# A change to a kernel

A Trainium2 kernel in raw Bass. Each change is traced through the code before it is run; then its result is given, and at the end why.

## The inputs

From the reference program:

~~~python
kernel_name = 'mk_gnn_resnorm_d4_gnn_r32_5c7e2c'
~~~

The reference program's inputs, by name, type and shape:

~~~text
x: float32 [3125, 96]
src: int32 [103125]
dst: int32 [103125]
edge_attr_96: float32 [103125, 96]
edge_weight: float32 [103125]
L0_gnn_weight: float32 [96, 96]
L0_gnn_bias: float32 [96]
L1_gnn_W1: float32 [96, 96]
L1_gnn_b1: float32 [96]
L1_gnn_W2: float32 [96, 96]
L1_gnn_b2: float32 [96]
L1_gnn_W3: float32 [96, 96]
L1_gnn_b3: float32 [96]
L2_gnn_W1: float32 [96, 96]
L2_gnn_b1: float32 [96]
L2_gnn_W2: float32 [96, 96]
L2_gnn_b2: float32 [96]
L2_gnn_gn1_w: float32 [96]
L2_gnn_gn1_b: float32 [96]
L2_gnn_gn1_a: float32 [96]
L2_gnn_gn2_w: float32 [96]
L2_gnn_gn2_b: float32 [96]
L2_gnn_gn2_a: float32 [96]
L3_gnn_Wq: float32 [96, 96]
L3_gnn_bq: float32 [96]
L3_gnn_Wk: float32 [96, 96]
L3_gnn_bk: float32 [96]
L3_gnn_We: float32 [96, 96]
L3_gnn_be: float32 [96]
L3_gnn_Wv: float32 [96, 96]
L3_gnn_bv: float32 [96]
~~~

## The kernel

This version passes the check below. Parts that the changes do not touch are left out, as marked.

~~~python
from contextlib import ExitStack
import numpy as np
import concourse.bass as bass
from concourse import mybir
F32 = mybir.dt.float32
BF16 = mybir.dt.bfloat16
I32 = mybir.dt.int32
ALU = mybir.AluOpType
ACT = mybir.ActivationFunctionType
AX = mybir.AxisListType
P = 128
HALF_P = P // 2
N = 3125
D = 96
E = 103125
HEADS = 8
# ... lines 17 to 21 left out
BANK = 512
NB = -(-N // BANK)
BLOCKS = [(b * BANK, min(N, (b + 1) * BANK)) for b in range(NB)]
HALF = (NB // 2) * BANK
PB = 5
G = 8
NG = -(-E // (P * G))
ET = NG * G
EPAD = ET * P
# ... lines 31 to 35 left out
PLACES = NT * WINDOW
# ... lines 37 to 41 left out
Q4 = 4
SPAN_Q = 32
QPARTS = 3
Q_LANES = QPARTS * SPAN_Q
NQ = ET // Q4
SLOTS = 8
ROUNDS = NQ // SLOTS
ROWW = D + HEADS
NACC = 2
Q_ROWS = NPAD + P
# ... lines 52 to 54 left out
assert NG % 2 == 1 and NT % 5 == 0 and NQ - SLOTS * ROUNDS == 2 and CELLS < 1 << 24
assert PLACES <= 256 and NT * REACH <= BANK and LANES * NT == N and LANES + 2 < P and (NPAIR + HALF_ROUND - 1) // ROUND == NT and (NT - 1) % SLOTS_B == 0
class Phase:
# ... lines 58 to 65 left out
    def ps(self, name, shape):
        return self.stack.enter_context(self.nc.psum_tensor(f"{self.name}_{name}", shape, F32))
# ... lines 68 to 70 left out
def node_major(psum):
    return psum[:, 0:PB * BANK].rearrange("p (b c) -> p b c", c=BANK)[:, :, 0:PB * D]
# ... lines 73 to 80 left out
def node_cols(t):
    return (t // PB) * BANK + (t % PB) * D
# ... lines 83 to 86 left out
def reaches(step, n):
    return not isinstance(step, int) or step >= n
def later(i, s, n):
    return i + (s + n) // SLOTS, (s + n) % SLOTS
def build_adjacency(nc, key, dst_i, w_cols, src_flat, dst_flat, key_dram, dstf_dram, adj):
    ctx = ExitStack()
    with ctx:
        mem = Phase(nc, ctx, "build_adjacency")
# ... lines 95 to 106 left out
        before = mem.sb("before", [P, P], BF16)
# ... lines 108 to 115 left out
        sums = [mem.ps(f"sums{s}", [P, G, 5]) for s in range(2)]
# ... lines 117 to 131 left out
        def _(sp):
# ... lines 133 to 143 left out
            with sp.Fori(1, NG // 2) as i:
# ... lines 145 to 150 left out
        def _(act):
# ... lines 152 to 154 left out
            with act.Fori(0, NT) as t:
# ... lines 156 to 160 left out
        def _(pool):
# ... lines 162 to 180 left out
            with pool.Fori(0, NG // 2) as i:
# ... lines 182 to 186 left out
        def _(pe):
# ... lines 188 to 208 left out
            with pe.Fori(0, NG // 2) as i:
# ... lines 210 to 212 left out
        def _(dve):
# ... lines 214 to 267 left out
            with dve.Fori(0, NG // 2 - 1) as i:
# ... lines 269 to 295 left out
        last = nc.vector.tensor_scalar(out[:, t, :], x[:, t, :], mean[:, t:t + 1], sd[:, t:t + 1], ALU.subtract, ALU.mult)
    return last
def first_pass(nc, x_nm, adj, adj_count, adj_weight, x, agg):
    ctx = ExitStack()
    with ctx:
        mem = Phase(nc, ctx, "first_pass")
# ... lines 302 to 308 left out
        acc = mem.ps("acc", [P, NB * BANK])
# ... lines 310 to 323 left out
        def _(sp):
# ... lines 325 to 327 left out
            def store(t, s):
                sp.wait_ge(counts_ready, t + 1)
                sp.dma_start(count_rows[bass.ds(t, 1)].squeeze(0), count[:, s]).then_inc(stored[s], 16)
                sp.wait_ge(weights_ready, t + 1)
                sp.dma_start(weight_rows[bass.ds(t, 1)].squeeze(0), weight[:, s]).then_inc(stored[s], 16)
            load(0, 0)
            load(1, 1)
            with sp.Fori(0, NT // 2 - 1) as i:
                for s in range(2):
                    store(2 * i + s, s)
                    load(2 * i + s + 2, s)
            store(NT - 3, 0)
            load(NT - 1, 0)
            store(NT - 2, 1)
            store(NT - 1, 0)
# ... lines 343 to 345 left out
        def _(act):
# ... lines 347 to 356 left out
            with act.Fori(1, NT // 2) as i:
# ... lines 358 to 363 left out
        def _(pe):
# ... lines 365 to 375 left out
            with pe.Fori(1, NT // 2) as i:
# ... lines 377 to 380 left out
        def _(dve):
# ... lines 382 to 404 left out
            with dve.Fori(1, NT // 2) as i:
# ... lines 406 to 410 left out
def add_edges(nc, key, dst_f, ring_col, in_reach, parts, hi_f, strip, x_lanes, ident, ci, x, w_blocks, c_blocks, last_stored):
    ctx = ExitStack()
    with ctx:
        mem = Phase(nc, ctx, "add_edges")
        counts = mem.sb("counts", [P, NT, P], BF16)
        hot_lo = [mem.sb(f"hot_lo{s}", [P, 4, G, P], BF16) for s in range(2)]
        hot = [mem.sb(f"hot{s}", [P, G, PLACES], BF16) for s in range(2)]
# ... lines 418 to 430 left out
        ps_four = [mem.ps(f"ps_four{s}", [P, 2, BANK]) for s in range(2)]
        ps_odeg = mem.ps("ps_odeg", [P, NT + 1])
# ... lines 433 to 463 left out
        def rounds(eng, body, apart):
# ... lines 465 to 467 left out
            if apart < LAST_ROUND:
                with eng.Fori(apart, LAST_ROUND) as r:
# ... lines 470 to 473 left out
        def is_last(g):
            return isinstance(g, int) and g == NG - 1
# ... lines 476 to 514 left out
        def _(act):
# ... lines 516 to 527 left out
            def convert(r, n):
                if n == 0:
                    act.wait_ge(block_done, r - 1)
                    if reaches(r, 3):
# ... lines 532 to 536 left out
            def body(r, batches):
                for k in batches:
                    g, s = 4 * r - 2 + k, k % 2
                    act.wait_ge(lo_ready, g + 1)
                    for j in range(G):
# ... lines 542 to 544 left out
                        if j % 2 == 1:
                            done.then_inc(parts_ready, 1)
                            u = 4 * k + j // 2
                            if u in CONVERT_AT and reaches(r, 2):
# ... lines 549 to 555 left out
        def _(pe):
# ... lines 557 to 564 left out
            def body(r, batches):
                for k in batches:
                    g, s = 4 * r - 2 + k, k % 2
                    at = spots(g)
                    for u in range(2):
                        q = 2 * g + u
                        pe.wait_ge(hot_ready, q + 1)
                        if reaches(q, 2):
# ... lines 573 to 576 left out
                        for m in range(Q4):
# ... lines 578 to 581 left out
                            nc.tensor.matmul(cells[:, 0], hot_lo[s][:, 0, e, :], hot[s][:, e, :], start=False, stop=m == Q4 - 1)
                            last = nc.tensor.matmul(ps_odeg[:], hot_lo[s][:, 0, e, :], hot_hi[s][:, e, :],
                                                    start=isinstance(g, int) and g == 0 and e == 0, stop=is_last(g) and e == G - 1)
                            if is_last(g) and e == G - 1:
                                last.then_inc(odeg_ps, 1)
                            for part in range(3):
                                last = nc.tensor.matmul(cells[:, 1], hot_lo[s][:, 1 + part, e, :], hot[s][:, e, :],
# ... lines 589 to 592 left out
        def _(dve):
# ... lines 594 to 615 left out
            def places(g, s, half):
# ... lines 617 to 619 left out
                nc.vector.tensor_tensor(pairs(hot[s][:, half * m:(half + 1) * m, :], n), row, table, ALU.is_equal).then_inc(hot_ready, 1)
# ... lines 621 to 636 left out
            def add(q, u, at):
                cells = strip[:, :, :, bass.ds(at, REACH)]
                if reaches(q, 1):
                    dve.wait_ge(added, q)
                dve.wait_ge(multiplied, q + 1)
                nc.vector.tensor_tensor(cells, cells, ps_four[u][:, :, 0:NT * REACH].rearrange("p c (t n) -> p c t n", n=REACH),
                                        ALU.add).then_inc(added, 1)
# ... lines 644 to 649 left out
            def body(r, batches):
                if r < 2:
                    dve.wait_ge(strip_clear, r + 1)
                if reaches(r, 3):
                    dve.wait_ge(heads_clear, 2 * (r - 2))
                    dve.wait_ge(overlap_clear, (r - 3) // SLOTS_B + 1)
                if reaches(r, 4):
                    dve.wait_ge(tails_clear, 2 * (r - 3))
                ats = columns(4 * r - 2 + batches[0], 2 * len(batches))
                for k in batches:
# ... lines 660 to 662 left out
                    closes = k == 0 and reaches(r, 2)
# ... lines 664 to 706 left out
            dve.wait_ge(added, NQ)
# ... lines 708 to 712 left out
def graph_layers(nc, w_blocks, c_blocks, weights, rows, columns, kvq_w, kvq_b, kv_dram, q3_dram, ident, ci, x, eps, last_stored):
# ... lines 714 to 720 left out
    with ctx:
        mem = Phase(nc, ctx, "graph_layers")
# ... lines 723 to 760 left out
        acc = [mem.ps(f"acc{s}", [P, BANK]) for s in range(2)]
        turn = [mem.ps(f"turn{s}", [P, BANK]) for s in range(2)]
        prod = [mem.ps(f"prod{s}", [P, BANK]) for s in range(2)]
        deg = [mem.ps(f"deg{s}", [P, BANK]) for s in range(2)]
# ... lines 765 to 896 left out
        def _(act):
# ... lines 898 to 911 left out
            def deviation(b):
                act.wait_ge(var_ready, b + 1)
                nc.scalar.activation(sd[:], mv[:, 1:2], ACT.Sqrt, bias=eps[:, 0:1]).then_inc(sd_ready, 1)
# ... lines 915 to 928 left out
            for k in range(PASSES):
                for b in range(NT):
# ... lines 931 to 939 left out
                    if k == 0:
                        if b > 0:
                            deviation(b - 1)
# ... lines 943 to 947 left out
                        if b == NT - 1:
                            deviation(b)
# ... lines 950 to 956 left out
                    elif k > 3:
                        act.wait_ge(prod_done, j + 1)
                        nc.scalar.copy(feat[k % 2][:, nodes(b)], prod[j % 2][0:D, 0:L]).then_inc(prod_copied, 1)
# ... lines 960 to 991 left out
        def _(pe):
# ... lines 993 to 998 left out
            def product(j):
# ... lines 1000 to 1008 left out
                out = prod[j % 2]
# ... lines 1010 to 1042 left out
            for j in range(JOBS):
# ... lines 1044 to 1072 left out
                if b == NT - 1 and k > 3:
# ... lines 1074 to 1085 left out
                    def out_turn(c):
# ... lines 1087 to 1090 left out
                        for u in range(PB):
                            into = acc[c % 2][0:D, u * L:(u + 1) * L] if u < 4 else prod[c % 2][0:D, 0:L]
# ... lines 1093 to 1114 left out
        def _(dve):
# ... lines 1116 to 1175 left out
            def normalise(j, n):
                b = j % NT
                a = y[j % 2]
                nc.vector.bn_stats(st[0:L], a[0:L])
                dve.drain()
                nc.vector.bn_aggr(mv[0:L], st[0:L])
                dve.drain()
                dve.sem_inc(var_ready, 1)
                dve.wait_ge(sd_ready, n + 1)
                nc.vector.reciprocal(sd[0:L], sd[0:L])
                dve.drain()
                nc.vector.tensor_scalar(x[0:L, b, :], a[0:L], mv[0:L, 0:1], sd[0:L], ALU.subtract, ALU.mult).then_inc(x_ready, 1)
            def finish(j):
                k, b = divmod(j, NT)
                dve.wait_ge(prod_done, j + 1)
                out = prod[j % 2][0:L, 0:D]
                if k == 0:
                    nc.vector.tensor_tensor(y[j % 2][0:L], out, x[0:L, b, :], ALU.add).then_inc(prod_read, 1)
                    dve.drain()
                    normalise(j, b)
# ... lines 1196 to 1203 left out
                normalise(j, NT + b)
# ... lines 1205 to 1283 left out
            def xT_copy(c):
                dve.wait_ge(out_turned, c + 1)
                at = (PB * c + 4) * L
                nc.vector.tensor_copy(xT[0:D, at:at + L], prod[c % 2][0:D, 0:L]).then_inc(xT_dve, 1)
# ... lines 1288 to 1332 left out
def first_layer_out(nc, ws, biases, ident, adj_weight, x, agg, w_deg, eps):
    ctx = ExitStack()
    with ctx:
        mem = Phase(nc, ctx, "first_layer_out")
# ... lines 1337 to 1348 left out
        acc = mem.ps("acc", [P, NB * BANK])
        small = mem.ps("small", [P, NT, 2])
# ... lines 1351 to 1441 left out
def convolutions(nc, adj_count, adj_weight, weights, rows, columns, ident, x, w_deg, eps):
    W_PASSES, C_PASSES = 3, 2
    SLOTS = PB
    NG_READY = NT // PB
    ctx = ExitStack()
    with ctx:
        mem = Phase(nc, ctx, "convolutions")
# ... lines 1449 to 1457 left out
        zero = mem.sb("zero2", [P, BANK], BF16)
# ... lines 1459 to 1466 left out
        acc = mem.ps("acc2", [P, NB * BANK])
# ... lines 1468 to 1485 left out
        turned_read = mem.sem("turned_read")
# ... lines 1487 to 1492 left out
        def _(sp):
# ... lines 1494 to 1504 left out
            for k in range(PASSES):
                with sp.Fori(1 if k == 0 else 0, NT // SLOTS) as i:
# ... lines 1507 to 1510 left out
        def _(act):
            act.wait_ge(dis_max, 1)
            nc.scalar.activation(dis[:], dis[:], ACT.Sqrt).then_inc(dis_sqrt, 1)
            for k in range(PASSES):
                def hand_over(i):
                    act.wait_ge(g_ready, NG_READY * k + i + 1)
                    for j in range(SLOTS):
                        if not (k == 0 and isinstance(i, int)):
# ... lines 1519 to 1521 left out
                with act.Fori(1, NT // SLOTS) as i:
# ... lines 1523 to 1537 left out
        def _(pe):
# ... lines 1539 to 1541 left out
            for k in range(PASSES):
                if products:
                    pe.wait_ge(product_read, min(products, W_PASSES))
                if turns:
                    pe.wait_ge(turned_read, turns)
                for lo, hi in BLOCKS:
                    nc.tensor.matmul(acc[0:D, lo:hi], zero[:, 0:D], zero[:, 0:hi - lo], start=True, stop=False)
                with pe.Fori(0, NT // SLOTS) as i:
# ... lines 1550 to 1585 left out
        def _(dve):
# ... lines 1587 to 1601 left out
            for k in range(PASSES):
                dve.wait_ge(sums_ready, k + 1)
                nc.vector.tensor_copy(agg[:, HALF:N], acc[0:D, HALF:N]).then_inc(agg_ready, 1)
                if k < W_PASSES:
                    def tiles(tile, b):
                        return tile[:, PB * b:PB * (b + 1), :]
                    def scale(b):
                        dve.wait_ge(product_ps, NT // PB * k + b + 1)
                        done = nc.vector.tensor_tensor(tiles(tmp, b), acc[:, b * BANK:b * BANK + PB * D].rearrange("p (j d) -> p j d", d=D),
# ... lines 1611 to 1630 left out
                    if k == W_PASSES - 1:
# ... lines 1632 to 1635 left out
                        nc.vector.tensor_copy(xT[:], acc[0:D, 0:NPAD]).then_inc(turned_read, 1)
# ... lines 1637 to 1668 left out
                if n == 0:
                    nc.vector.tensor_copy(xT[:, 0:N], agg[:, 0:N])
                    dve.wait_ge(turned_ps, 2)
                    nc.vector.tensor_copy(by_bank(g), node_major(acc)).then_inc(turned_read, 1)
                    dve.drain()
                    dve.sem_inc(g_ready, NG_READY)
                else:
                    dve.wait_ge(turned_ps, 3)
                    nc.vector.tensor_copy(by_bank(tmp), node_major(acc)).then_inc(turned_read, 1)
# ... lines 1678 to 1682 left out
def examine_edges(nc, src_i, dst_i, dst_cols, src_cols, dst_flat, w_cols, dstf_dram, key, dst_f, rel, minus_node, first_node,
                  in_reach, is_sorted, parts, hi_f, ring_col, strip, ident, eps):
    ctx = ExitStack()
    with ctx:
        mem = Phase(nc, ctx, "examine_edges")
# ... lines 1688 to 1695 left out
        steps = mem.sb("steps", [P, NQ])
# ... lines 1697 to 1702 left out
        turn = mem.sb("turn", [1, NQ])
        start = mem.sb("start", [1, NQ])
# ... lines 1705 to 1708 left out
        ps_first = mem.ps("ps_first", [P, 2 * BANK])
        ps_out = mem.ps("ps_out", [1, 4])
# ... lines 1711 to 1780 left out
        def _(pe):
            pe.wait_ge(dst_ready, 1)
            nc.tensor.matmul(ps_first[:, 0:BANK], ones[0:1, :], dst_f[0:1, 0:BANK], start=True, stop=True)
            nc.tensor.matmul(ps_first[:, BANK:ET], ones[0:1, :], dst_f[0:1, BANK:ET], start=True, stop=True).then_inc(first_ps, 1)
# ... lines 1785 to 1787 left out
        def _(dve):
# ... lines 1789 to 1824 left out
            nc.vector.tensor_tensor(by_four(reach[:]), by_four(ps_first[:, 0:ET]), steps[:].unsqueeze(2).broadcast_to((P, NQ, Q4)), ALU.subtract)
            nc.vector.tensor_tensor(by_four(rel[:]), by_four(dst_f[:]), steps[:].unsqueeze(2).broadcast_to((P, NQ, Q4)), ALU.subtract)
# ... lines 1827 to 1835 left out
            nc.vector.tensor_scalar(outside[:, 3:4], least[:], 0.0, None, ALU.is_lt).then_inc(outside_ready, 1)
            dve.wait_ge(src_ready, 1)
            nc.vector.tensor_scalar(hi_f[:], key[:], 1.0 / LANES, -0.496, ALU.mult, ALU.add)
            dve.wait_ge(out_ps, 1)
            nc.vector.reduce_sum(verdict[:], ps_out[:], axis=AX.X)
            dve.drain()
            nc.vector.tensor_scalar(is_sorted[:], verdict[:], 0.5, None, ALU.is_lt)
            nc.vector.tensor_scalar(hi_f[:], hi_f[:], 12582912.0, None, ALU.add)
def attention_tables(nc, kvq_w, kvq_b, kv_dram, q_dram, ident, x):
    ctx = ExitStack()
    with ctx:
        mem = Phase(nc, ctx, "attention_tables")
        xT = mem.sb("axT", [D + 1, NPAD])
        wkvq = mem.sb("awkvq", [D + 1, 3 * D])
        kvq = mem.sb("akvq", [P, NT, 3 * D])
        zero = mem.sb("tzero", [P, D])
        acc = mem.ps("acc3", [P, 4 * BANK])
        loaded = mem.sem("loaded")
        ones_ready = mem.sem("ones_ready")
        xT_ps = mem.sem("xT_ps")
        xT_ready = mem.sem("xT_ready")
        kvq_ps = mem.sem("kvq_ps")
        kvq_read = [mem.sem("kvq_read_act"), mem.sem("kvq_read_dve")]
        tables_stored = mem.sem("tables_stored")
        block = ctx.enter_context(nc.Block())
        H = 4 * BANK // P
        @block.sync
        def _(sp):
            sp.dma_start(wkvq[0:D, :], kvq_w).then_inc(loaded, 16)
            sp.dma_start(wkvq[D:D + 1, :], kvq_b).then_inc(loaded, 16)
            sp.wait_ge(ones_ready, 1)
            sp.dma_start(q_dram[NPAD:Q_ROWS, :], zero[:]).then_inc(tables_stored, 16)
            sp.wait_ge(kvq_read[0], NT // 2 + 1)
            sp.wait_ge(kvq_read[1], NT // 2)
            sp.dma_start(kv_dram.rearrange("(t p) c -> p t c", p=P), kvq[:, :, 0:2 * D]).then_inc(tables_stored, 16)
            sp.dma_start(q_dram[0:NPAD, :].rearrange("(t p) c -> p t c", p=P), kvq[:, :, 2 * D:3 * D]).then_inc(tables_stored, 16)
            sp.wait_ge(tables_stored, 48)
        @block.scalar
        def _(act):
            act.wait_ge(xT_ps, 1)
            nc.scalar.copy(xT[0:D, 0:H * P], acc[0:D, 0:H * P]).then_inc(xT_ready, 1)
            act.wait_ge(xT_ps, 2)
            nc.scalar.copy(xT[0:D, H * P:NPAD], acc[0:D, 0:NPAD - H * P]).then_inc(xT_ready, 1)
            for t in range(0, NT, 2):
                act.wait_ge(kvq_ps, t + 1)
                at = (t % 4) * BANK
                nc.scalar.copy(kvq[:, t, :], acc[:, at:at + 3 * D]).then_inc(kvq_read[0], 1)
        @block.tensor
        def _(pe):
            for t in range(NT):
                if t == H:
                    last.then_inc(xT_ps, 1)
                    pe.wait_ge(xT_ready, 1)
                at = t % H * P
                last = nc.tensor.transpose(acc[0:D, at:at + P], x[:, t, :], ident[:])
            last.then_inc(xT_ps, 1)
            pe.wait_ge(xT_ready, 2)
            pe.wait_ge(ones_ready, 1)
            pe.wait_ge(loaded, 32)
            for t in range(NT):
                if t >= 4:
                    pe.wait_ge(kvq_read[t % 2], t // 2 - 1)
                at = (t % 4) * BANK
                nc.tensor.matmul(acc[:, at:at + 3 * D], xT[:, t * P:(t + 1) * P], wkvq[:], start=True, stop=True).then_inc(kvq_ps, 1)
        @block.vector
        def _(dve):
            nc.vector.memset(zero[:], 0.0)
            nc.vector.memset(xT[D:D + 1, :], 1.0).then_inc(ones_ready, 1)
            for t in range(1, NT, 2):
                dve.wait_ge(kvq_ps, t + 1)
# ... lines 1906 to 1911 stand in the diff
        iota_i = mem.sb("viota_i", [P, SPAN_Q], I32)
        iota = mem.sb("viota", [P, SPAN_Q])
        wes = mem.sb("vwe", [D + 1, D])
        attr = mem.sb("vattr", [D + 1, SLOTS, Q4 * P])
        drow = mem.sb("vdrow", [Q_LANES, SLOTS, Q4 * P])
        q_rows = mem.sb("q_rows", [Q_LANES, SLOTS, D], BF16)
        hot = [mem.sb(f"hot{s}", [P, Q4, SPAN_Q]) for s in range(SLOTS)]
        hot_T = [mem.sb(f"hot_T{s}", [Q_LANES, Q4, P], BF16) for s in range(SLOTS)]
        far = [mem.sb(f"far{s}", [Q_LANES, Q4 * P]) for s in range(2)]
        one = mem.sb("one", [P, 1])
        src4 = [mem.sb(f"vsrc4_{s}", [P, Q4], I32) for s in range(SLOTS)]
        kv = [mem.sb(f"vkv{s}", [P, Q4, 2 * D]) for s in range(SLOTS)]
        prod = mem.sb("vprod", [P, Q4, D])
        score = mem.sb("vscore", [P, Q4, HEADS])
        msg = [mem.sb(f"vmsg{s}", [P, Q4, ROWW]) for s in range(SLOTS)]
        sums_T = mem.sb("sums_T", [ROWW, Q_ROWS])
        tile_T = mem.sb("tile_T", [ROWW, LANES])
        z = mem.sb("z", [P, HEADS])
        res = mem.sb("res", [P, D])
# ... lines 1931 to 1940 stand in the diff
        one_ready = mem.sem("one_ready")
        edges_landed = [mem.sem(f"edges_landed{s}") for s in range(SLOTS)]
        src_ready = mem.sem("src_ready")
        kv_landed = [mem.sem(f"kv_landed{s}") for s in range(SLOTS)]
        hot_ready = mem.sem("hot_ready")
        far_ready = mem.sem("far_ready")
        hot_T_ready = mem.sem("hot_T_ready")
        eq_ready = mem.sem("eq_ready")
        clip_ready = mem.sem("clip_ready")
        exp_ready = mem.sem("exp_ready")
        msg_ready = mem.sem("msg_ready")
        sums_ready = mem.sem("sums_ready")
        sums_added = mem.sem("sums_added")
        turned_ps = mem.sem("turned_ps")
        turned_read = mem.sem("turned_read")
        tile_ready = mem.sem("tile_ready")
        var_ready = mem.sem("var_ready")
        sd_ready = mem.sem("sd_ready")
        out_ready = mem.sem("out_ready")
        out_stored = mem.sem("out_stored")
        past_waits = mem.sem("past_waits")
# ... lines 1962 to 1967 stand in the diff
            sp.dma_start(wes[:], we).then_inc(loaded, 16)
            sp.wait_ge(ones_ready, 1)
            q3_rows = q3_dram.rearrange("n (k c) -> (n k) c", k=QPARTS)
            def load(i, s):
                q = SLOTS * i + s
                if reaches(q, SLOTS):
                    sp.wait_ge(far_ready, q - SLOTS + 1)
                    sp.wait_ge(eq_ready, q - SLOTS + 1)
                sp.dma_start(attr[0:D, s, :], attr_T[:, bass.ds(q * (Q4 * P), Q4 * P)]).then_inc(edges_landed[s], 16)
                sp.dma_start(drow[:, s, :], dstf_dram[bass.ds(q * (Q4 * P), Q4 * P)].partition_broadcast(Q_LANES)).then_inc(edges_landed[s], 16)
                at = sp.value_load(first_node[0:1, bass.ds(q, 1)], min_val=0, max_val=N)
                sp.dma_start(q_rows[:, s, :], q3_rows[bass.ds(at * QPARTS, Q_LANES), :]).then_inc(edges_landed[s], 16)
            def store(t):
                sp.wait_ge(out_ready, t + 1)
                sp.dma_start(out[bass.ds(t * L, L), :], x[0:L, bass.ds(t, 1), :].squeeze(1)).then_inc(out_stored, 16)
            for i in range(3):
# ... lines 1984 to 1992 stand in the diff
                store(t)
            sp.wait_ge(out_stored, 16 * NT)
        @block.gpsimd
        def _(pool):
            nc.gpsimd.iota(iota_i[:], pattern=[[1, SPAN_Q]], base=0, channel_multiplier=0).then_inc(iota_ready, 1)
            def gather(i, s):
                q = SLOTS * i + s
                pool.wait_ge(src_ready, q + 1)
                if reaches(q, SLOTS):
                    pool.wait_ge(msg_ready, q - SLOTS + 1)
                pool.sem_inc(past_waits, 1)
                for k in range(Q4):
                    nc.gpsimd.indirect_dma_start(
                        out=kv[s][:, k, :], out_offset=None, in_=kv_dram,
                        in_offset=bass.IndirectOffsetOnAxis(ap=src4[s][:, k:k + 1], axis=0)).then_inc(kv_landed[s], 16)
            for s in range(SLOTS):
                gather(0, s)
            with pool.Fori(1, ROUNDS) as i:
                for s in range(SLOTS):
                    gather(i, s)
            for s in range(NQ - SLOTS * ROUNDS):
                gather(ROUNDS, s)
        @block.scalar
        def _(act):
            def indices(i, s):
                q = SLOTS * i + s
                if reaches(q, SLOTS):
                    act.wait_ge(kv_landed[s], 16 * Q4 * i)
                nc.scalar.activation(src4[s][:], src_i[:, bass.ds(q * Q4, Q4)], ACT.Copy).then_inc(src_ready, 1)
            def turned_hot(i, s):
                q = SLOTS * i + s
                act.wait_ge(edges_landed[s], 48 * (i + 1))
                nc.scalar.activation(far[s % 2][:], drow[:, s, :], ACT.Abs, bias=minus_node[0:Q_LANES, bass.ds(q, 1)]).then_inc(far_ready, 1)
                act.wait_ge(far_ready, q + 1)
                if reaches(q, SLOTS):
                    act.wait_ge(eq_ready, q - SLOTS + 1)
                nc.scalar.activation(hot_T[s][:].rearrange("p k e -> p (k e)"), far[s % 2][:], ACT.Relu, scale=-1.0,
                                     bias=one[0:Q_LANES]).then_inc(hot_T_ready, 1)
            def weigh(i, s):
                act.wait_ge(clip_ready, SLOTS * i + s + 1)
                nc.scalar.activation(msg[s][:, :, D:ROWW], score[:], ACT.Exp,
                                     scale=1.0 / float(np.sqrt(np.float32(HD)))).then_inc(exp_ready, 1)
            def deviation(t):
                act.wait_ge(var_ready, t + 1)
                nc.scalar.activation(sd[0:L], mv[0:L, 1:2], ACT.Sqrt, bias=eps[0:L, 0:1]).then_inc(sd_ready, 1)
            def take_tile(t, groups):
                act.wait_ge(sums_added, groups)
                if reaches(t, 1):
                    act.wait_ge(turned_ps, t)
                nc.scalar.activation(tile_T[:], sums_T[:, bass.ds(t * L, L)], ACT.Copy).then_inc(tile_ready, 1)
# ... lines 2043 to 2075 stand in the diff
        def _(pe):
            pe.wait_ge(loaded, 16)
            def edges(i, s):
# ... lines 2079 to 2090 stand in the diff
                pe.wait_ge(msg_ready, q + 1)
# ... lines 2092 to 2121 stand in the diff
        def _(dve):
            nc.vector.memset(one[:], 1.0).then_inc(one_ready, 1)
            nc.vector.memset(attr[D:D + 1, :, :], 1.0).then_inc(ones_ready, 1)
            nc.vector.memset(sums_T[:], 0.0)
            dve.wait_ge(iota_ready, 1)
            nc.vector.tensor_copy(iota[:], iota_i[:])
            dve.drain()
            def prepare(i, s):
                q = SLOTS * i + s
                if reaches(q, SLOTS):
                    dve.wait_ge(sums_ready, q - SLOTS + 1)
                nc.vector.tensor_tensor(hot[s][:], iota[:].unsqueeze(1).broadcast_to((P, Q4, SPAN_Q)),
                                        rel[:, bass.ds(q * Q4, Q4)].unsqueeze(2).broadcast_to((P, Q4, SPAN_Q)),
                                        ALU.is_equal).then_inc(hot_ready, 1)
            def attend(i, s):
# ... lines 2137 to 2145 stand in the diff
                nc.vector.tensor_scalar(score[:], score[:], CLIP, -CLIP, ALU.min, ALU.max).then_inc(clip_ready, 1)
            def weigh(i, s):
                dve.wait_ge(exp_ready, SLOTS * i + s + 1)
                nc.vector.tensor_tensor(msg[s][:, :, 0:D].rearrange("p k (h c) -> p k h c", c=HD),
                                        kv[s][:, :, D:2 * D].rearrange("p k (h c) -> p k h c", c=HD),
                                        msg[s][:, :, D:ROWW].unsqueeze(3).broadcast_to((P, Q4, HEADS, HD)),
                                        ALU.mult).then_inc(msg_ready, 1)
            def add(i, s):
# ... lines 2154 to 2160 stand in the diff
                dve.drain()
                nc.vector.reciprocal(z[0:L], z[0:L])
                dve.drain()
                nc.vector.tensor_tensor(res[0:L].rearrange("p (h c) -> p h c", c=HD), ps_o[0:L, 0:D].rearrange("p (h c) -> p h c", c=HD),
                                        z[0:L].unsqueeze(2).broadcast_to((L, HEADS, HD)), ALU.mult).then_inc(turned_read, 1)
                dve.wait_ge(turned_read, t + 1)
                nc.vector.tensor_tensor(res[0:L], x[0:L, bass.ds(t, 1), :].squeeze(1), res[0:L], ALU.add)
                dve.drain()
                nc.vector.bn_stats(st[0:L], res[0:L])
            def variance(t):
                dve.drain()
                nc.vector.bn_aggr(mv[0:L], st[0:L]).then_inc(var_ready, 1)
            def normalise(t):
                dve.wait_ge(sd_ready, t + 1)
# ... lines 2175 to 2205 stand in the diff
    with ctx:
        mem = Phase(nc, ctx, "attention_general")
        dstf = mem.sb("adstf", [P, ET])
        dst_off = mem.sb("adst_off", [P, ET])
        dump_i = mem.sb("adump_i", [P, 1], I32)
        dump = mem.sb("adump", [P, 1])
        before = mem.sb("abefore", [P, P])
        zero = mem.sb("azero", [P, 26 * ROWW])
        wes = mem.sb("awe", [D + 1, D])
        attr = mem.sb("attr", [D + 1, 2, Q4 * P])
        drow = mem.sb("drow", [P, 2, Q4 * P])
        eq = mem.sb("aeq", [P, 2, Q4, P])
        eqb = mem.sb("aeqb", [P, Q4, P])
        earlier = mem.sb("aearlier", [P, Q4])
        first_off = mem.sb("afirst_off", [P, Q4])
        src4 = [mem.sb(f"src4_{s}", [P, Q4], I32) for s in range(2)]
        dst4 = [mem.sb(f"dst4_{s}", [P, Q4], I32) for s in range(2)]
        row4 = [mem.sb(f"row4_{s}", [P, Q4], I32) for s in range(2)]
        kv = [mem.sb(f"kv{s}", [P, Q4, 2 * D]) for s in range(2)]
        qg = [mem.sb(f"qg{s}", [P, Q4, D]) for s in range(2)]
        prod = mem.sb("prod", [P, Q4, D])
        score = mem.sb("score", [P, Q4, HEADS])
        msg = [mem.sb(f"msg{s}", [P, Q4, ROWW]) for s in range(2)]
        pay = [mem.sb(f"apay{s}", [P, Q4, ROWW]) for s in range(2)]
        other = mem.sb("other", [P, NT, ROWW])
        ps_e = [mem.ps(f"ps_e{s}", [P, Q4, D]) for s in range(2)]
        ps_m = [mem.ps(f"ps_m{s}", [P, Q4, ROWW]) for s in range(2)]
        loaded = mem.sem("loaded")
        consts_ready = mem.sem("consts_ready")
        zero_ready = mem.sem("zero_ready")
        zeroed = mem.sem("zeroed")
        attr_ones = mem.sem("attr_ones")
        edges_landed = [mem.sem(f"edges_landed{s}") for s in range(2)]
        kv_landed = [mem.sem(f"kv_landed{s}") for s in range(2)]
        prep_ready = mem.sem("prep_ready")
        e_ready = mem.sem("e_ready")
        clip_ready = mem.sem("clip_ready")
        exp_ready = mem.sem("exp_ready")
        msg_ready = mem.sem("msg_ready")
        sums_ready = mem.sem("sums_ready")
        pay_ready = mem.sem("pay_ready")
        row_landed = [mem.sem(f"arow_landed{k}") for k in range(Q4)]
        sums_back = mem.sem("sums_back")
        past_waits = mem.sem("past_waits")
        block = ctx.enter_context(nc.Block())
        CLIP = 5.0 * float(np.sqrt(np.float32(HD)))
        @block.sync
        def _(sp):
            sp.dma_start(wes[:], we).then_inc(loaded, 16)
            sp.wait_ge(attr_ones, 1)
            def load(q, s, first=False):
                if not first:
                    sp.wait_ge(prep_ready, q - 1)
                    sp.wait_ge(e_ready, q - 1)
                sp.dma_start(attr[0:D, s, :], attr_T[:, bass.ds(q * (Q4 * P), Q4 * P)]).then_inc(edges_landed[s], 16)
                sp.dma_start(drow[:, s, :], dstf_dram[bass.ds(q * (Q4 * P), Q4 * P)].partition_broadcast(P)).then_inc(edges_landed[s], 16)
            load(0, 0, True)
            load(1, 1, True)
            with sp.Fori(1, NQ // 2) as i:
                for s in range(2):
                    load(2 * i + s, s)
            for k in range(Q4):
                sp.wait_ge(row_landed[k], 16 * NQ)
            for tile, sums in ((total, sums_dram[0]), (other, sums_dram[1])):
                sp.dma_start(tile[:], sums[0:NPAD, :].rearrange("(t p) c -> p t c", p=P)).then_inc(sums_back, 16)
        @block.gpsimd
        def _(pool):
            nc.gpsimd.iota(dump_i[:], pattern=[[1, 1]], base=NPAD, channel_multiplier=1)
            nc.gpsimd.memset(before[:], 1.0)
            pool.drain()
# ... lines 2276 to 2280 left out
            def gather(q, s, k):
                nc.gpsimd.indirect_dma_start(
                    out=kv[s][:, k, :], out_offset=None, in_=kv_dram,
# ... lines 2284 to 2289 left out
            def scatter(q, s, k):
                if k >= NACC:
                    pool.wait_ge(row_landed[k - NACC], 16 * (q + 1))
                elif not isinstance(q, int) or q > 0:
# ... lines 2294 to 2299 left out
            def step(q, s, first=False):
# ... lines 2301 to 2304 left out
                for k in range(Q4):
                    gather(q, s, k)
                    if not isinstance(q, int) or q > 0:
# ... lines 2308 to 2310 left out
            step(0, 0, True)
            step(1, 1, True)
            with pool.Fori(1, NQ // 2) as i:
                for s in range(2):
                    step(2 * i + s, s)
            pool.wait_ge(pay_ready, NQ)
            for k in range(Q4):
                scatter(NQ - 1, 1, k)
        @block.scalar
        def _(act):
# ... lines 2321 to 2323 left out
            def step(q, s, first=False):
                act.wait_ge(clip_ready, q + 1)
                nc.scalar.activation(msg[s][:, :, D:ROWW], score[:], ACT.Exp, scale=1.0 / float(np.sqrt(np.float32(HD)))).then_inc(exp_ready, 1)
# ... lines 2327 to 2331 left out
            step(0, 0, True)
            step(1, 1, True)
            with act.Fori(1, NQ // 2) as i:
                for s in range(2):
                    step(2 * i + s, s)
        @block.tensor
        def _(pe):
            pe.wait_ge(loaded, 16)
            def edges(q, s, use, first=False):
                pe.wait_ge(edges_landed[s], 32 * (use + 1))
                if not first:
                    pe.wait_ge(msg_ready, q - 1)
                for k in range(Q4):
                    last = nc.tensor.matmul(ps_e[s][:, k, :], attr[:, s, k * P:(k + 1) * P], wes[:], start=True, stop=True)
                last.then_inc(e_ready, 1)
            def add_up(q, s, first=False):
# ... lines 2348 to 2350 left out
                for k in range(Q4):
                    last = nc.tensor.matmul(ps_m[s][:, k, :], eq[:, s, k, :], msg[s][:, k, :], start=True, stop=True)
                last.then_inc(sums_ready, 1)
            edges(0, 0, 0, True)
            edges(1, 1, 0, True)
            add_up(0, 0, True)
            edges(2, 0, 1)
            add_up(1, 1, True)
            with pe.Fori(1, NQ // 2 - 1) as i:
                edges(2 * i + 1, 1, i)
                add_up(2 * i, 0)
                edges(2 * i + 2, 0, i + 1)
                add_up(2 * i + 1, 1)
            edges(NQ - 1, 1, NQ // 2 - 1)
            add_up(NQ - 2, 0)
            add_up(NQ - 1, 1)
        @block.vector
        def _(dve):
            nc.vector.memset(zero[:], 0.0).then_inc(zero_ready, 1)
            nc.vector.memset(attr[D:D + 1, :, :], 1.0).then_inc(attr_ones, 1)
# ... lines 2371 to 2394 left out
            def attend(q, s, use, first=False):
                dve.wait_ge(kv_landed[s], 32 * Q4 * (use + 1))
                nc.vector.tensor_tensor(prod[:], kv[s][:, :, 0:D], qg[s][:], ALU.mult)
                dve.drain()
                dve.wait_ge(e_ready, q + 1)
                nc.vector.tensor_tensor(prod[:], prod[:], ps_e[s][:], ALU.mult)
                dve.drain()
                nc.vector.reduce_sum(score[:].rearrange("p k h -> p (k h)"), prod[:].rearrange("p k (h c) -> p (k h) c", c=HD), axis=AX.X)
                dve.drain()
                nc.vector.tensor_scalar(score[:], score[:], CLIP, -CLIP, ALU.min, ALU.max).then_inc(clip_ready, 1)
                dve.wait_ge(exp_ready, q + 1)
                nc.vector.tensor_tensor(msg[s][:, :, 0:D].rearrange("p k (h c) -> p k h c", c=HD),
                                        kv[s][:, :, D:2 * D].rearrange("p k (h c) -> p k h c", c=HD),
                                        msg[s][:, :, D:ROWW].unsqueeze(3).broadcast_to((P, Q4, HEADS, HD)),
# ... lines 2409 to 2414 left out
            with dve.Fori(1, NQ // 2 - 1) as i:
# ... lines 2416 to 2419 left out
            prepare(NQ - 1, 1, NQ // 2 - 1)
            attend(NQ - 2, 0, NQ // 2 - 1)
            attend(NQ - 1, 1, NQ // 2 - 1)
            dve.wait_ge(sums_back, 16 * NACC)
            nc.vector.tensor_tensor(total[:], total[:], other[:], ALU.add)
def attention_out(nc, total, x, eps, out):
    ctx = ExitStack()
    with ctx:
        mem = Phase(nc, ctx, "attention_out")
# ... lines 2429 to 2450 left out
        def _(dve):
            nc.vector.tensor_scalar(z[:], total[:, :, D:ROWW], 1e-6, None, ALU.add)
# ... lines 2453 to 2462 left out
def build(nc, a):
# ... lines 2464 to 2472 left out
    sums_dram = [dram(f"sums_dram{i}", [ACC_ROWS, ROWW]) for i in range(NACC)]
# ... lines 2474 to 2477 left out
    with (
# ... lines 2479 to 2483 left out
        nc.sbuf_tensor("minus_node", [P, NQ], F32) as minus_node,
        nc.sbuf_tensor("first_node", [1, NQ], I32) as first_node,
# ... lines 2486 to 2492 left out
    ):
# ... lines 2494 to 2496 left out
        ring_col = until_added.enter_context(nc.sbuf_tensor("ring_col", [1, NQ], I32))
# ... lines 2498 to 2510 left out
        with nc.Else():
            build_adjacency(nc, key, dst_i, a["w_cols"], a["src_flat"], a["dst_flat"], key_dram, dstf_dram, adj)
            with nc.sbuf_tensor("w_deg", [P, NT], F32) as w_deg:
# ... lines 2514 to 2520 left out
                with nc.sbuf_tensor("total_all", [P, NT, ROWW], F32) as total:
                    attention_general(nc, a["attr_T"], a["we"], src_i, dst_i, dstf_dram, kv_dram, q_dram, sums_dram, total)
                    attention_out(nc, total, x, eps, a["out"])
def kernel(**inputs):
# ... lines 2525 to 2534 left out
    attr = np.zeros((D, EPAD), np.float32)
    attr[:, :E] = given["edge_attr_96"].T
    x = np.zeros((NPAD, D), np.float32)
    x[:N] = given["x"]
    arrays = {
# ... lines 2540 to 2544 left out
        "attr_T": attr,
# ... lines 2546 to 2562 left out
~~~

## The check

Each version is built for the chip and then run in the instruction-level simulator with its race detector on. The run must end, and the outputs must be finite and agree with the reference within bounds. A version can fail by a data race, a semaphore race, a deadlock, NaN or inf, wrong values, a read of memory that it has not written, or a refusal by the build. The simulator fills memory that was never written with NaN and refuses most reads of bytes that still belong to an earlier tile.

## Change 1, to the kernel above

~~~diff
--- before.py
+++ after.py
@@ -1906,6 +1906,7 @@
                 at = (t % 4) * BANK
                 nc.vector.tensor_copy(kvq[:, t, :], acc[:, at:at + 3 * D]).then_inc(kvq_read[1], 1)
 def attention_windowed(nc, attr_T, we, src_i, rel, minus_node, first_node, dstf_dram, kv_dram, q3_dram, ident, x, eps, out):
+    BANKS = 3
     ctx = ExitStack()
     with ctx:
         mem = Phase(nc, ctx, "attention_windowed")
@@ -1931,10 +1932,11 @@
         st = mem.sb("st", [P, 6])
         mv = mem.sb("mv", [P, 2])
         sd = mem.sb("sd", [P, 1])
-        ps_e = [mem.ps(f"vps_e{s}", [P, Q4, D]) for s in range(2)]
-        ps_q = [mem.ps(f"vps_q{s}", [P, Q4, D]) for s in range(2)]
-        ps_s = [mem.ps(f"vps_s{s}", [ROWW, SPAN_Q]) for s in range(2)]
-        ps_o = mem.ps("vps_o", [P, BANK])
+        ps_e = [mem.ps(f"vps_e{s}", [P, Q4, D]) for s in range(BANKS)]
+        ps_q = [mem.ps(f"vps_q{s}", [P, Q4, D]) for s in range(BANKS)]
+        ps_sums = [mem.ps(f"vps_s{s}", [P, BANK]) for s in range(2)]
+        ps_s = [bank[0:ROWW, 0:SPAN_Q] for bank in ps_sums]
+        ps_o = ps_sums[1][:, SPAN_Q:SPAN_Q + ROWW]
         loaded = mem.sem("loaded")
         iota_ready = mem.sem("iota_ready")
         ones_ready = mem.sem("ones_ready")
@@ -1962,6 +1964,7 @@
         block = ctx.enter_context(nc.Block())
         L = LANES
         HALF_SLOTS = SLOTS // 2
+        TURN_AT = HALF_SLOTS + 2
         CLIP = 5.0 * float(np.sqrt(np.float32(HD)))
         @block.sync
         def _(sp):
@@ -1984,9 +1987,9 @@
                 for s in range(SLOTS):
                     load(i, s)
             with sp.Fori(3, ROUNDS) as i:
-                store(i - 3)
                 for s in range(SLOTS):
                     load(i, s)
+                store(i - 3)
             for s in range(NQ - SLOTS * ROUNDS):
                 load(ROUNDS, s)
             for t in range(ROUNDS - 3, NT):
@@ -2043,33 +2046,30 @@
             for s in range(SLOTS):
                 indices(0, s)
             act.wait_ge(one_ready, 1)
-            turned_hot(0, 0)
-            turned_hot(0, 1)
+            for s in range(3):
+                turned_hot(0, s)
             for s in range(SLOTS):
                 weigh(0, s)
                 indices(1, s)
-                turned_hot(*later(0, s, 2))
-            with act.Fori(1, ROUNDS - 1) as i:
+                turned_hot(*later(0, s, 3))
+            def round_of(i):
                 for s in range(SLOTS):
                     weigh(i, s)
-                    indices(i + 1, s)
-                    if s == HALF_SLOTS:
+                    if not isinstance(i, int) or SLOTS * (i + 1) + s < NQ:
+                        indices(i + 1, s)
+                    if s == TURN_AT - 1:
                         take_tile(i - 1, SLOTS * i + HALF_SLOTS)
-                    if s == SLOTS - 1:
-                        deviation(i - 1)
-                    turned_hot(*later(i, s, 2))
-            for s in range(SLOTS):
-                weigh(ROUNDS - 1, s)
-                if SLOTS * ROUNDS + s < NQ:
-                    indices(ROUNDS, s)
-                if s == HALF_SLOTS:
-                    take_tile(ROUNDS - 2, SLOTS * (ROUNDS - 1) + HALF_SLOTS)
-                if s == SLOTS - 1:
-                    deviation(ROUNDS - 2)
-                if SLOTS * (ROUNDS - 1) + s + 2 < NQ:
-                    turned_hot(*later(ROUNDS - 1, s, 2))
+                    if s == 0 and reaches(i, 2):
+                        deviation(i - 2)
+                    if not isinstance(i, int) or SLOTS * i + s + 3 < NQ:
+                        turned_hot(*later(i, s, 3))
+            round_of(1)
+            with act.Fori(2, ROUNDS - 1) as i:
+                round_of(i)
+            round_of(ROUNDS - 1)
             for s in range(NQ - SLOTS * ROUNDS):
                 weigh(ROUNDS, s)
+            deviation(ROUNDS - 2)
             take_tile(NT - 1, NQ)
             deviation(NT - 1)
         @block.tensor
@@ -2079,12 +2079,13 @@
                 q = SLOTS * i + s
                 pe.wait_ge(edges_landed[s], 48 * (i + 1))
                 pe.wait_ge(hot_T_ready, q + 1)
-                if reaches(q, 2):
-                    pe.wait_ge(clip_ready, q - 1)
+                back = BANKS if s >= SLOTS % BANKS else SLOTS % BANKS
+                if reaches(q, BANKS):
+                    pe.wait_ge(clip_ready, q - back + 1)
                 for k in range(Q4):
-                    nc.tensor.matmul(ps_e[s % 2][:, k, :], attr[:, s, k * P:(k + 1) * P], wes[:], start=True, stop=True)
+                    nc.tensor.matmul(ps_e[s % BANKS][:, k, :], attr[:, s, k * P:(k + 1) * P], wes[:], start=True, stop=True)
                 for k in range(Q4):
-                    last = nc.tensor.matmul(ps_q[s % 2][:, k, :], hot_T[s][:, k, :], q_rows[:, s, :], start=True, stop=True)
+                    last = nc.tensor.matmul(ps_q[s % BANKS][:, k, :], hot_T[s][:, k, :], q_rows[:, s, :], start=True, stop=True)
                 last.then_inc(eq_ready, 1)
             def add_up(i, s):
                 q = SLOTS * i + s
@@ -2092,30 +2093,33 @@
                 pe.wait_ge(hot_ready, q + 1)
                 if reaches(q, 2):
                     pe.wait_ge(sums_added, q - 1)
+                if s == TURN_AT + 1 and reaches(i, 1):
+                    pe.wait_ge(turned_read, i)
                 for k in range(Q4):
-                    last = nc.tensor.matmul(ps_s[s % 2][:], msg[s][:, k, :], hot[s][:, k, :], start=k == 0, stop=k == Q4 - 1)
+                    last = nc.tensor.matmul(ps_s[s % 2], msg[s][:, k, :], hot[s][:, k, :], start=k == 0, stop=k == Q4 - 1)
                 last.then_inc(sums_ready, 1)
             def turn_sums(t):
                 pe.wait_ge(tile_ready, t + 1)
+                pe.wait_ge(sums_added, SLOTS * (t + 1) + TURN_AT if not isinstance(t, int) or t + 1 < ROUNDS else NQ)
                 if reaches(t, 1):
                     pe.wait_ge(turned_read, t)
                 nc.tensor.transpose(ps_o[0:L, 0:ROWW], tile_T[:], ident[0:ROWW, 0:ROWW]).then_inc(turned_ps, 1)
             edges(0, 0)
+            edges(0, 1)
             for s in range(SLOTS):
-                edges(*later(0, s, 1))
+                edges(*later(0, s, 2))
                 add_up(0, s)
             def round_of(i):
                 for s in range(SLOTS):
-                    edges(*later(i, s, 1))
-                    if s == HALF_SLOTS + 1:
+                    if not isinstance(i, int) or SLOTS * i + s + 2 < NQ:
+                        edges(*later(i, s, 2))
+                    if s == TURN_AT:
                         turn_sums(i - 1)
                     add_up(i, s)
             round_of(1)
             with pe.Fori(2, ROUNDS) as i:
                 round_of(i)
             for s in range(NQ - SLOTS * ROUNDS):
-                if SLOTS * ROUNDS + s + 1 < NQ:
-                    edges(ROUNDS, s + 1)
                 add_up(ROUNDS, s)
             turn_sums(NT - 1)
         @block.vector
@@ -2137,9 +2141,9 @@
                 q = SLOTS * i + s
                 dve.wait_ge(kv_landed[s], 16 * Q4 * (i + 1))
                 dve.wait_ge(eq_ready, q + 1)
-                nc.vector.tensor_tensor(prod[:], kv[s][:, :, 0:D], ps_q[s % 2][:], ALU.mult)
-                dve.drain()
-                nc.vector.tensor_tensor(prod[:], prod[:], ps_e[s % 2][:], ALU.mult)
+                nc.vector.tensor_tensor(prod[:], kv[s][:, :, 0:D], ps_q[s % BANKS][:], ALU.mult)
+                dve.drain()
+                nc.vector.tensor_tensor(prod[:], prod[:], ps_e[s % BANKS][:], ALU.mult)
                 dve.drain()
                 nc.vector.reduce_sum(score[:].rearrange("p k h -> p (k h)"), prod[:].rearrange("p k (h c) -> p (k h) c", c=HD), axis=AX.X)
                 dve.drain()
@@ -2154,7 +2158,7 @@
                 q = SLOTS * i + s
                 at = dve.value_load(first_node[0:1, bass.ds(q, 1)], min_val=0, max_val=N)
                 dve.wait_ge(sums_ready, q + 1)
-                nc.vector.tensor_tensor(sums_T[:, bass.ds(at, SPAN_Q)], sums_T[:, bass.ds(at, SPAN_Q)], ps_s[s % 2][:], ALU.add).then_inc(sums_added, 1)
+                nc.vector.tensor_tensor(sums_T[:, bass.ds(at, SPAN_Q)], sums_T[:, bass.ds(at, SPAN_Q)], ps_s[s % 2], ALU.add).then_inc(sums_added, 1)
             def divide(t):
                 dve.wait_ge(turned_ps, t + 1)
                 nc.vector.tensor_scalar(z[0:L], ps_o[0:L, D:ROWW], 1e-6, None, ALU.add)
@@ -2175,31 +2179,37 @@
                 nc.vector.reciprocal(sd[0:L], sd[0:L])
                 dve.drain()
                 nc.vector.tensor_scalar(x[0:L, bass.ds(t, 1), :].squeeze(1), res[0:L], mv[0:L, 0:1], sd[0:L], ALU.subtract, ALU.mult).then_inc(out_ready, 1)
-            out_steps = (divide, variance, normalise)
             prepare(0, 0)
             prepare(0, 1)
             for s in range(SLOTS):
                 attend(0, s)
                 prepare(*later(0, s, 2))
-                if s > 0:
-                    add(0, s - 1)
+                if s > 1:
+                    add(0, s - 2)
                 weigh(0, s)
             def round_of(i):
                 for s in range(SLOTS):
                     attend(i, s)
                     prepare(*later(i, s, 2))
-                    add(*later(i, s, -1))
+                    add(*later(i, s, -2))
                     weigh(i, s)
-                    if s >= HALF_SLOTS + 1:
-                        out_steps[s - HALF_SLOTS - 1](i - 1)
-            with dve.Fori(1, ROUNDS) as i:
+                    if s == 1 and reaches(i, 2):
+                        normalise(i - 2)
+                    if s == TURN_AT:
+                        divide(i - 1)
+                    if s == TURN_AT + 1:
+                        variance(i - 1)
+            round_of(1)
+            with dve.Fori(2, ROUNDS) as i:
                 round_of(i)
             for s in range(NQ - SLOTS * ROUNDS):
                 attend(ROUNDS, s)
-                add(*later(ROUNDS, s, -1))
+                add(*later(ROUNDS, s, -2))
                 weigh(ROUNDS, s)
-            add(*later(ROUNDS, NQ - SLOTS * ROUNDS, -1))
-            for step in out_steps:
+            normalise(ROUNDS - 2)
+            for s in range(2):
+                add(*later(ROUNDS, NQ - SLOTS * ROUNDS, s - 2))
+            for step in (divide, variance, normalise):
                 step(NT - 1)
 def attention_general(nc, attr_T, we, src_i, dst_i, dstf_dram, kv_dram, q_dram, sums_dram, total):
     ctx = ExitStack()
~~~

### Trace

1. Hunks in order.
 - `BANKS = 3` is added.
 - `ps_e` and `ps_q` go from two buffers to `BANKS`. `ps_s` and `ps_o` become views into two `[P, BANK]` tensors `ps_sums`, with `ps_o` at columns 32 to 136 of `ps_sums[1]`.
 - `TURN_AT = HALF_SLOTS + 2`.
 - SP: `store(i - 3)` moves behind the loads.
 - ACT: `turned_hot` runs three ahead; `take_tile` stands at `s == TURN_AT - 1`; `deviation(i - 2)` moves to slot 0 of the following round.
 - PE: edges run two ahead with a `back` wait on `clip_ready`; `add_up` gains a `turned_read` wait; `turn_sums` gains a `sums_added` wait and moves to `s == TURN_AT`.
 - DVE: `attend` indexes by `BANKS`; `add` lags by two slots; `divide`, `variance` and `normalise` are re-placed.

2. Constants. `LANES * NT == N` with N = 3125, `NT % 5 == 0` and `LANES + 2 < P` fits NT = 25, LANES = 125. E = 103125 gives NG = 101, ET = 808, NQ = 202. With SLOTS = 8, ROUNDS = 25 and two groups remain, as the assert requires. HALF_SLOTS = 4, TURN_AT = 6.

3. PSUM space: do the new tensors fit? `[P, Q4, D]` is 4*96*4 = 1536 bytes, one bank if each starts at a bank. Six of these plus two full 2048-byte tensors make 8 banks, 16 KiB, the whole of a partition as the Trainium skill's PSUM page gives it. `graph_layers` in the same file holds eight bank-sized tensors in its phase, so all eight can be had; each phase releases its stack. It fits, with nothing over.

4. Three-bank rotation on `ps_e` and `ps_q`. Slots 0 to 7 use banks 0,1,2,0,1,2,0,1. Is reuse guarded across the round edge? Slot 0 of the next round takes bank 0, last used by slot 6, two groups back; `back` is 2 there and the wait is `clip_ready >= q - 1`, so attend q-2 has ended. Slot 1 likewise against slot 7. Slot 2 takes bank 2, last used by slot 5, five back; `back` = 3 waits for attend q-3, which is later. Slots 3 to 7 are three back exactly. `reaches(q, BANKS)` drops only q = 0, 1, 2. Closed.

5. Two-ahead edges: can they stall the start? PE issues edges 0, 1, then at s = 6 of round 0 edges(1,0), q = 8, waiting `clip_ready >= 7`. DVE attend(0,6) needs `eq_ready >= 7`, from edges(0,6), issued at s = 4. The DVE work before it includes add(0,3) at s = 5, needing add_up(0,3), issued at s = 3. That advances. ACT's `turned_hot` for q = 8 comes after weigh(0,5), which needs only `clip_ready` 6. Nothing closes a cycle there.

6. The shared bank. `ps_s[1]` and `ps_o` lie in one bank, and the Trainium skill says TensorE writing while VectorE reads one bank and quadrant raises a collision. Is the read of `ps_o` kept from odd `add_up` writes? `divide` ends with the multiply that increments `turned_read`. In round i, `add_up(i, 7)` waits `turned_read >= i`, that is divide(i-1) complete. The transpose itself waits `sums_added >= 8(t+1) + 6`; with t = i-1 this is add of q = 8i+5, the last odd slot before it. `add_up(i, 6)` uses the other bank. Collisions are excluded, and `start` clearing bits does not erase finished data. The guards are sound as orderings.

7. Can that transpose wait be met? Run round 1 on DVE. In round 0, `if s > 1: add(0, s - 2)` issues adds 0 to 5: six increments. In round 1, `add(*later(i, s, -2))` issues at s = 0 add(0,6), s = 1 add(0,7), s = 2 add(1,0), s = 3 add(1,1), s = 4 add(1,2), s = 5 add(1,3), s = 6 add(1,4). That is seven more, 13 in all. Only then, after weigh(1,6), comes `if s == TURN_AT: divide(i - 1)`, i.e. divide(0), whose first line is `dve.wait_ge(turned_ps, t + 1)`, so `turned_ps >= 1`.

8. The only increment of `turned_ps` is on the transpose in `turn_sums`. PE reaches turn_sums(0) at s = 6 of round 1. With t = 0, `t + 1 < ROUNDS` holds, so it waits `sums_added >= 8*1 + 6 = 14`. Add number 14 is add(1,5), issued by DVE at s = 7 of round 1, behind divide(0) in DVE's program order. `sums_added` is incremented in `add` alone. So DVE stands at 13 waiting for PE, and PE waits for 14 from DVE.

9. Could any other engine break this? ACT's take_tile(0) at s = 5 waits 12, which add(1,3) meets, so `tile_ready` reaches 1 and PE passes its first wait. After that ACT reaches weigh(1,7), which waits for attend(1,7), also behind divide(0). SP and Pool come to waits on `eq_ready`, `far_ready` or `msg_ready` that need further progress. Nothing outside DVE raises `sums_added`. The cycle holds on every schedule.

10. Remaining places. At the end, turn_sums(24) waits `sums_added >= NQ` = 202, and DVE issues both trailing adds before divide(24): that one is met. The moved `store(i - 3)` at i = 3 waits `out_ready >= 1`, from normalise(0) in DVE round 2; no cycle with load(3, s), which waits on round 2 groups. `far[s % 2]` is written and read on ACT only, and `hot_T[s]` still waits on `eq_ready`. `score` is overwritten by attend only after DVE's weigh waited `exp_ready`. No race is seen before round 1, slot 6.

11. Weighing. Everything before round 1 slot 6 looks ordered, and `ps_o` is not yet touched there. The branch choice lies in left-out lines; with the windowed path taken, DVE and PE lock on 13 against 14 in the first trip that turns a tile. The forecast is a hang.

Verdict before the run: it deadlocks (chance of passing: 3 in 100).

### Result

The version deadlocked.

~~~text
DeadlockException: Deadlock detected!
simulate(): machine quiescent with 11 timeline(s) still parked — deadlock:
  Core 0: DVE waits for PE, PE waits for DVE.
  The program has branches, so an instruction said to be still to come may never run.
  Core 0: DVE is stuck at I-16018 (TensorScalarPtr, kernel.py:2164): attention_windowed_turned_ps (Sem131) is 0 and must be >= 1. PE I-15384 (Matmult, kernel.py:2106) would add 1, but PE is stuck at it; 2 more instructions would add to it.
  Core 0: PE is stuck at I-15384 (Matmult, kernel.py:2106): attention_windowed_sums_added (Sem130) is 13 and must be >= 14. DVE I-16048 (TensorTensor, kernel.py:2161) would add 1, but comes 21 instructions after I-16018, where DVE is stuck; 12 more instructions would add to it.
  Core 0: SP is stuck at I-21097 (FusedRegOps, just before kernel.py:1979): attention_windowed_eq_ready (Sem125) is 17 and must be >
~~~

## Trying a fix

Steps 7 and 8 found it: DVE parks in divide(0) on turned_ps 0 of 1, while PE's transpose has sums_added 13 of 14. Add 14 is add(1, 5), issued at slot 7. The repair tried here puts divide behind that add and keeps the shared-bank wait.

~~~diff
--- before.py
+++ after.py
@@ -2196,7 +2196,6 @@
                     if s == 1 and reaches(i, 2):
                         normalise(i - 2)
-                    if s == TURN_AT:
+                    if s == TURN_AT + 1:
                         divide(i - 1)
-                    if s == TURN_AT + 1:
                         variance(i - 1)
             round_of(1)
~~~

At slot 7 of round i, DVE issues add(i, 5), count 8i + 6, before divide(i - 1), so the transpose can run. The new risk is PE's add_up(i, 7), which waits for that divide; DVE needs its sums only at slot 1 of the next round. Before the divide, attend(i, 7) needs edges issued at PE slot 5. The order of variance, deviation and normalise stays. A race hidden behind the first turned tile remains possible. Chance of passing: 88 in 100.

The patched version failed with a data race.

~~~text
RaceCondition: Single-core race (core 0)
READ(attention_windowed_sums_T) without proper synchronization with prior op WRITE(attention_windowed_sums_T) which is DVE instruction #3285, but this READ is only synchronized with DVE instructions through #3283.
Prior Instruction I-16506 : DVE TensorTensor out=[dt.float32@attention_windowed_sums_T_set:R[DVE_tmp_16509][[3328, 104], [1, 32]]] in=[dt.float32@attention_windowed_sums_T_set:R[DVE_tmp_16509][[3328, 104], [1, 32]], dt.float32@attention_windowed_vps_s0_set:[[512, 104], [1, 32]]] op=AluOpType.add  update:S[attention_windowed_sums_added]++1
[cut]
~~~

### A second try, on top of the first

The run ends in a race, not the deadlock: the first fault is gone and one it hid now shows. The prior write, I-16506, is an add from vps_s0 into sums_T, DVE #3285; the read is ordered only through #3283. The message is cut before it names the reader. In the rounds, attend puts drains between two adds. In the tail, change 1's `for s in range(2):` issues add(25, 0), from bank 0, then add(25, 1), with only `sums_ready` waited for between. The second reads its window of sums_T while the first may be unfinished. The numbers fit: normalise(23) drains, then issues its last tensor_scalar, then the add comes, two past the drain. A repair must order the second add's read after the first's write; a drain before each tail add does so locally.

~~~diff
--- before.py
+++ after.py
@@ -2208,4 +2208,5 @@
             normalise(ROUNDS - 2)
             for s in range(2):
+                dve.drain()
                 add(*later(ROUNDS, NQ - SLOTS * ROUNDS, s - 2))
             for step in (divide, variance, normalise):
~~~

The drain ahead of add(25, 1) completes add(25, 0) before overlapping columns of sums_T are read. It adds no semaphore wait, so it cannot close a cycle with PE or ACT. Every other pair of adds has the drains of attend between them. take_tile(24) waits for sums_added 202, and the transpose for the same count. The remaining risk is that the reader, cut from the message, is another instruction. Chance of passing: 90 in 100.

The patched version passed the check.

The run confirms the lag of `divide` and the tail drain together, in the simulator and not on a chip. The first try had run the lag alone, and it got past the deadlock; the drain was not tested alone. Both faults are cured. The drain before `add(25, 0)` is more than needed. "Every other pair of adds has the drains of attend between them" is false: `add(24, 7)` and `add(25, 0)` have that of `normalise(23)`. Given up is a slot of slack: `add_up(i, 7)` on PE now waits for a `divide` of DVE's slot 7.

## Why change 1 failed

Each engine meets its waits in program order, so a count must be reachable by what the other engine issues ahead of its own wait on the handover. The rule comes from the code. Before the change `ps_o` had a tensor of its own and `turn_sums` had no `sums_added` wait.

The second fault has another rule: the Trainium skill's Vector engine page says that a read after a write on the same engine is not made safe by program order, and lists a semaphore or an instruction between as what removes the stale read. The tail adds touch windows of `sums_T` that may overlap. Before the change the last two adds had `weigh` between them, and the second add waited for the `sums_ready` of an `add_up` that had waited for that `weigh`'s `msg_ready`; the rounds still have the drains of `attend`.

A chip would hang likewise on the first fault; the Trainium skill lists unsatisfiable semaphore waits as a cause of hangs (not run).

The trace in hindsight. The forecast was right, by the real cause: steps 7 and 8 decided it. Two details are false, and neither touches the verdict. Step 6 says that `divide` ends with the multiply that increments `turned_read`; the multiply is only its last read of `ps_o`, and the residual add and `bn_stats` follow it. Step 9 leaves `src_ready` out of the waits: by the code Pool passes `gather(2, 6)`, whose `msg_ready` count of 15 is met, and stops in `gather(2, 7)` at `src_ready` 24, which ACT gives only after `weigh(1, 7)`.

Step 10 stopped short at the tail: it found the waits there met and did not ask what orders the last two adds on `sums_T`, of q = 200 and 201. The first try's run got past the deadlock and showed a race on `sums_T`, in a message cut before it names the reader; with the drain between the two adds the patched version passed.

Step 11 left the branch open; the result shows that the windowed path ran. Step 2 inferred NT from the printed asserts, since its definition is left out.

To carry over. When a wait is added before a cross-engine handover, or the work that such a wait counts is delayed, count the increments the other engine has issued before its own wait on that handover. A count one slot too high locks both engines. When work is delayed by another slot, check also what now separates its last pieces in the tail.
